# A change to a kernel

A Trainium2 kernel in raw Bass. Each change is traced through the code before it is run; then its result is given, and at the end why.

## The inputs

The reference program's inputs, by name, type and shape:

~~~text
x: float32 [16, 128, 128]
ctx_1024: float32 [16, 77, 128]
g_xattn: float32 [1]
g_ffn: float32 [1]
L0_xattn_Wq_c: float32 [128, 128]
L0_xattn_bq_c: float32 [128]
L0_xattn_Wk_s: float32 [128, 128]
L0_xattn_bk_s: float32 [128]
L0_xattn_Wv_s: float32 [128, 128]
L0_xattn_bv_s: float32 [128]
L0_xattn_Wq_s: float32 [128, 128]
L0_xattn_bq_s: float32 [128]
L0_xattn_Wk_c: float32 [128, 128]
L0_xattn_bk_c: float32 [128]
L0_xattn_Wv_c: float32 [128, 128]
L0_xattn_bv_c: float32 [128]
L0_xattn_Wg: float32 [128, 256]
L0_xattn_bg: float32 [128]
L0_ffn_gate_w: float32 [8, 128]
L0_ffn_gate_b: float32 [8]
L0_ffn_w0: float32 [8, 256, 128]
L0_ffn_b0: float32 [8, 256]
L0_ffn_w1: float32 [8, 256, 128]
L0_ffn_b1: float32 [8, 256]
L0_ffn_w2: float32 [8, 128, 256]
L0_ffn_b2: float32 [8, 128]
~~~

## The kernel

This version passes the check below. Parts that the changes do not touch are left out, as marked.

~~~python
from contextlib import ExitStack
import concourse.bass as bass
from concourse import mybir
F32 = mybir.dt.float32
F32R = mybir.dt.float32r
BF16 = mybir.dt.bfloat16
I32 = mybir.dt.int32
ALU = mybir.AluOpType
ACT = mybir.ActivationFunctionType
AX = mybir.AxisListType.X
B = 16
L = 128
D = 128
S = 77
E = 8
H = 256
G = 2
NG = B // G
NQ = NG // 2
T = B * L
SCALE = 1.0 / float(D) ** 0.5
EPS = 1e-5
FAR = 1.0e30
LIST = T + L
NBLK = 2 * T // L + E - 1
EARLY_G = 5
K = 12
NTAB = (NBLK + 3) // 4 * 4
REST = NBLK - K
AHEAD = 4
NW = 6
WROW = 2 * H + 4
IDLE = E - 1
ROW = D + 4
Y_ROWS = 2 * T + (E + IDLE) * L
NS = 8
PARTS = 4
XS_ROWS = E * LIST + IDLE * L
W_NAMES = ["Wq_c", "Wk_c", "Wk_s", "Wq_s", "Wv_s", "Wv_c", "WvT_s", "WvT_c", "WgT_1", "WgT_2"]
V_NAMES = ["bq_c", "bk_c", "bk_s", "bq_s", "bv_s", "bv_c", "bg", "g_x", "g_f"]
SETS = [(0, 2), (2, 8), (8, 16)]
N_PACK = len(W_NAMES) * D + len(V_NAMES) + 2 * E
FIRST_W = 4
N_FIRST = FIRST_W * D + len(V_NAMES) + 2 * E
C_ID, C_IT, C_LT, C_UT, C_EXP, C_BASE, C_JS, C_LIST = 0, 128, 256, 384, 392, 400, 408, 408 + NBLK
C_SEM = C_LIST + E
C_STEP = C_SEM + NS
C_NJS = C_STEP + 2
N_CONST = C_NJS + NBLK
def flamingo_kernel(nc, x, ctx_in, ctx_T, wpack, w01, w2, b2, consts, dests, pads, out):
    ys = nc.dram_tensor("y_rows", (Y_ROWS, D), F32).ap()
    xs = nc.dram_tensor("xs_lists", (XS_ROWS, ROW), F32).ap()
    stack = ExitStack()
    with stack:
        def sb(name, shape, dt=F32):
            return stack.enter_context(nc.sbuf_tensor(name, shape, dt))
        def sem(name):
            return stack.enter_context(nc.semaphore(name))
        x_res = sb("x_res", [128, B, D])
        c_in = sb("c_in", [S, B, D])
        cT = sb("cT", [128, B, S])
        pack = sb("pack", [128, N_PACK])
        cst = sb("cst", [128, N_CONST])
        dest = sb("dest", [128, B])
        pad = sb("pad", [128, E + IDLE, ROW])
        pad_i = sb("pad_i", [128, E + IDLE])
        W = {n: pack[:, o:o + D] for n, o in
             [(n, i * D) for i, n in enumerate(W_NAMES[:FIRST_W])]
             + [(n, N_FIRST + i * D) for i, n in enumerate(W_NAMES[FIRST_W:])]}
        V = {n: pack[:, FIRST_W * D + i:FIRST_W * D + i + 1] for i, n in enumerate(V_NAMES)}
        o = FIRST_W * D + len(V_NAMES)
        gate_wT, gate_bB = pack[:, o:o + E], pack[:, o + E:o + 2 * E]
        ident = cst[:, C_ID:C_ID + 128]
        interpT = cst[0:S, C_IT:C_IT + L]
        A1T = sb("A1T", [128, D])
        A2T = sb("A2T", [128, D])
        Wqk = sb("Wqk", [128, 2, D])
        shift = sb("shift", [128, 3, 2])
        AG1T = sb("AG1T", [128, D])
        AG2T = sb("AG2T", [128, D])
        vec = sb("vec", [128, 7])
        g1b, g2b, bth, tgx, tgf, half_p = (vec[:, i:i + 1] for i in range(6))
        lt16 = sb("lt16", [128, 128], BF16)
        one16 = sb("one16", [128, 128], BF16)
        ones = sb("ones", [128, 8])
        stat = sb("stat", [128, 2, B, 6])
        mv = sb("mv", [128, 2, B, 2])
        var = sb("var", [128, 2, B])
        rstd = sb("rstd", [128, 2, B])
        lnb = sb("lnb", [128, B])
        halfn = sb("halfn", [128, B // 2])
        mean_w = sb("mean_w", [128, 128])
        gate_c = sb("gate_c", [128, E])
        xln = sb("xln", [128, B, D])
        tT = sb("tT", [128, 2, G * L])
        Gs = sb("Gs", [128, 2, NG, G * S])
        nb = sb("nb", [128, NG, 2 * G])
        rs = sb("rs", [128, NG, 2 * G])
        rcp = sb("rcp", [128, NG, 2 * G])
        P1 = sb("P1", [128, 2, G, 128])
        P2 = sb("P2", [S, 2, G, 128])
        PT = sb("PT", [128, 2, 2, G, 128])
        TT = sb("TT", [128, 2, 2, G * L])
        s2c = sb("s2c", [128, 2, G * L])
        th = sb("th", [128, 2, G * L])
        dif = sb("dif", [128, 2, G * L])
        gd = sb("gd", [128, 2, G * L])
        mix = sb("mix", [128, 2, G * L])
        rows = sb("rows", [128, B, 2, ROW])
        x3T = sb("x3T", [128, 2, G * L])
        Q = 2 * G
        lg = sb("lg", [128, G, E])
        top = sb("top", [128, G, 8])
        idx = sb("idx", [128, G, 8], mybir.dt.uint32)
        gap = sb("gap", [128, NG, G, 2])
        lean = sb("lean", [128, NG, G, 2])
        late = sb("late", [128, G, 2])
        oh = sb("oh", [128, 2, G, E])
        hot = sb("hot", [128, NG + 1, G + 1, E], BF16)
        prod = sb("prod", [128, 2, G, E])
        pos = sb("pos", [128, NG, 2, G], I32)
        end_i = sb("end_i", [1, E], I32)
        nbk_i = sb("nbk_i", [E, 1], I32)
        nbk = sb("nbk", [E, 1])
        bcum = sb("bcum", [E, 1])
        bcum_row = sb("bcum_row", [1, E])
        full_i = sb("full_i", [E, 1], I32)
        full = sb("full", [E, 1])
        taken = sb("taken", [E, 3])
        cmp_e = sb("cmp_e", [E, K])
        before_e = sb("before_e", [E, 1])
        cmp = sb("cmp", [E, REST])
        chosen_e = sb("chosen_e", [E, REST])
        e_i = sb("e_i", [1, NTAB], I32)
        r_i = sb("r_i", [1, NTAB], I32)
        ends = sb("ends", [1, 2, NS])
        ends_n = sb("ends_n", [1, 2, NS], I32)
        ends_i = sb("ends_i", [1, 2 * NS], I32)
        yin = sb("yin", [128, 2, B, D])
        wb = sb("wb", [128, NW, WROW])
        w2_f = sb("w2_f", [128, E, 2, D])
        b2_B = sb("b2_B", [128, E, D])
        xb = sb("xb", [128, NBLK, ROW])
        xT = sb("xT", [128, 2, 128])
        sl = sb("sl", [128, 3, H])
        aT = sb("aT", [128, 3, H])
        yr = sb("yr", [128, 2, D])
        yb = sb("yb", [128, NBLK, D])
        bank = [stack.enter_context(nc.psum_tensor(f"bank{i}", [128, 512], F32)) for i in range(8)]
        s_pack, s_cst, s_dest, s_pad, s_w2, s_b2 = (sem("in_" + n) for n in "pack cst dest pad w2 b2".split())
        s_x = [sem(f"in_x{q}") for q in range(3)]
        s_c = [sem(f"in_c{h}") for h in range(2)]
        s_cT = [sem(f"in_cT{h}") for h in range(2)]
        s_setup = sem("setup_memsets")
        s_one = sem("ones_made")
        s_cen = sem("centred_weights")
        s_fold = sem("fold_products")
        s_folded = sem("folded_weights")
        s_var1, s_rstd1, s_lnb, s_xln = sem("var1"), sem("rstd1"), sem("ln_shift"), sem("xln")
        s_tp, s_tT, s_g, s_gs, s_sc = sem("xc_transposed"), sem("xc_T_in_sbuf"), sem("G_made"), sem("G_in_sbuf"), sem("scores")
        s_nb, s_exp, s_prob = sem("neg_max"), sem("exps"), sem("probs")
        s_pt, s_ptc, s_t, s_tt = sem("probs_T"), sem("probs_T_in_sbuf"), sem("t_products"), sem("t_in_sbuf")
        s_gatep, s_mixp, s_th, s_gate, s_mix, s_mT, s_x2 = sem("gate_products"), sem("mix_products"), sem("gate_tanh"), sem("s2c_in_sbuf"), sem("mix"), sem("mix_T"), sem("x2")
        s_var2, s_rstd2, s_rows = sem("var2"), sem("rstd2"), sem("rows_ready")
        s_x3p, s_x3T, s_lg = sem("x3_transposed"), sem("x3T_in_sbuf"), sem("logits")
        s_cntg = sem("group_counts")
        s_copy = sem("rows_copied")
        s_lgr = sem("logits_read")
        s_dst = sem("destinations_set")
        s_pack2 = sem("in_pack_rest")
        s_oh, s_rank, s_rkr, s_pos = sem("one_hots"), sem("ranks"), sem("ranks_read"), sem("positions")
        s_scat, s_scat2 = sem("early_scattered"), sem("rest_scattered")
        s_ecnt, s_etab, s_etabv, s_etable = sem("early_counts"), sem("early_table_products"), sem("early_table_steps"), sem("early_table_ready")
        s_cnt, s_end, s_padw = sem("counts"), sem("list_ends"), sem("pads_written")
        s_tab = sem("table_products")
        s_tabv = sem("table_steps")
        s_table = sem("tables_ready")
        s_padm = sem("pads_made")
        s_padz = sem("pads_zero")
        s_xb = [sem(f"block_in{b}") for b in range(NBLK)]
        s_wb = [sem(f"block_weights{b}") for b in range(NW)]
        s_f1, s_f2, s_f4, s_f5, s_f6, s_f9, s_f10 = (
            sem(n) for n in "blk_xT blk_xT_in_sbuf blk_h blk_silu blk_act blk_y blk_y_weighted".split())
        s_yr = sem("blk_y_biased")
        s_land = [sem(f"block_landed{b}") for b in range(NS)]
        s_ends = sem("ends_ready")
        s_yin = [sem(f"y_in{c}") for c in range(PARTS + 1)]
        s_fin, s_out = sem("final_rows"), sem("stored")
        s_gap, s_lean, s_wts = sem("logit_gaps"), sem("gap_tanh"), sem("choice_weights")
        s_v = sem("vector_step")
        s_gmean, s_gatec = sem("gate_means"), sem("gate_centred")
        s_a = sem("scalar_step")
        def step(do, g):
            if 0 <= g < NG:
                do(g)
        def once(do, now, *s):
            if now:
                do(*s)
        lg_ps = bank[7][:, 256:256 + G * E].rearrange("p (q e) -> p q e", q=G)
        rk_ps = bank[1][:, 416:416 + G * E]
        def four(table, engine, most):
            return nc.values_load_multi_w_load_instructions(
                table, engines=[engine], min_val=0, max_val=most,
                skip_runtime_bounds_check_because="the table's entries are made within these bounds")[1]
        def pad_writer(eng, engine):
            at = [None] * E
            def write_pad(e):
                if e % 4 == 0:
                    eng.wait_ge(s_end, 1)
                    at[e:e + 4] = four(end_i[0:1, e:e + 4], engine, (E - 1) * LIST + T)
                eng.dma_start(xs[bass.ds(at[e], L), :], pad[:, e, :]).then_inc(s_padw, 16)
            return write_pad
        def stage(do, j):
            if 0 <= j < NBLK:
                do(j)
# ... lines 216 to 220 left out
        def h_bank(j, h):
            return bank[2 + 2 * (j % 2) + h]
        @block.sync
        def _(sp):
            def load_x(n):
                b0, b1 = SETS[n]
                sp.dma_start(x_res[:, b0:b1, :], xv[:, b0:b1, :]).then_inc(s_x[n], 16)
            load_x(0)
            sp.dma_start(pack[:, 0:N_FIRST], wpack[:, 0:N_FIRST]).then_inc(s_pack, 16)
# ... lines 230 to 243 left out
            def least_16(name, values):
                held = [sp.alloc_register(f"{name}_{i}") for i in range(len(values))]
                for r, v in zip(held, values):
                    sp.reg_alu(r, v, 16, ALU.max)
                return held
            def load_weights(j):
                if j % 4 == 0:
                    expert[j:j + 4] = four(e_i[0:1, j:j + 4], mybir.EngineType.SP, E - 1)
                if j >= NW:
                    sp.wait_ge(s_f6, 2 * (j - NW + 1))
                sp.dma_start(wb[:, j % NW, :], w01[bass.ds(expert[j], 1), :, :].rearrange("a p n -> p (a n)")
                             ).then_inc(s_wb[j % NW], 16)
            def load_block(j):
                if j % 4 == 0:
                    first_row[j:j + 4] = four(r_i[0:1, j:j + 4], mybir.EngineType.SP, XS_ROWS - L)
                sp.dma_start(xb[:, j, :], xs[bass.ds(first_row[j], L), :]).then_inc(s_xb[j], 16)
            first_row = [None] * NTAB
            sp.wait_ge(s_etable, 1)
            for j in range(NW):
                load_weights(j)
            sp.wait_ge(s_scat, 16 * 2 * G * EARLY_G)
            for j in range(K):
                load_block(j)
# ... lines 267 to 275 left out
            sp.wait_ge(s_padw, 16 * (E + 1))
            sp.wait_ge(s_scat2, 16 * 2 * G * (NG - EARLY_G))
            for j in range(K, K + 4):
                load_block(j)
            landed_least = [[None] * NS, [None] * NS]
            def read_least(part):
                for b in range(0, NS, 4):
                    at = part * NS + b
                    landed_least[part][b:b + 4] = least_16(f"landed_{at}", four(ends_i[0:1, at:at + 4], mybir.EngineType.SP, 16 * NBLK))
# ... lines 285 to 291 left out
            def wait_landed(part):
                for b in range(NS):
                    sp.wait_ge(s_land[b], landed_least[part][b])
# ... lines 295 to 300 left out
            for c in range(PARTS):
                b0, b1 = c * B // PARTS, (c + 1) * B // PARTS
                sp.wait_ge(s_fin, c + 1)
                sp.dma_start(ov[:, b0:b1, :], x_res[:, b0:b1, :]).then_inc(s_out, 16)
            for b in range(NS):
                sp.wait_ge(s_land[b], 16 * len(range(b, NBLK, NS)))
            sp.wait_ge(s_out, 16 * PARTS)
        @block.gpsimd
        def _(pool):
# ... lines 310 to 318 left out
            def Lpw(n):
                b0, b1 = SETS[n]
                pool.wait_ge(s_var1, n + 1)
                pool.tensor_tensor(rstd[:, 0, b0:b1], var[:, 0, b0:b1], halfn[:, 0:b1 - b0], ALU.pow).then_inc(s_rstd1, 1)
            def Dpw(g):
                pool.wait_ge(s_var2, g + 1)
                pool.tensor_tensor(rstd[:, 1, G * g:G * g + G], var[:, 1, G * g:G * g + G], halfn[:, 0:G],
                                   ALU.pow).then_inc(s_rstd2, 1)
            def scatter_row(j, k):
                def scatter_batch(g):
                    if (j, k) == (0, 0):
                        if g == 0:
                            pool.wait_ge(s_dst, 1)
                        pool.wait_ge(s_pos, g + 1)
                        pool.wait_ge(s_copy, g + 1)
                        pool.wait_ge(s_wts, g + 1)
                    pool.indirect_dma_start(
                        xs, bass.IndirectOffsetOnAxis(ap=pos[:, g, k, j:j + 1], axis=0),
                        rows[:, G * g + j, k, :], None).then_inc(s_scat if g < EARLY_G else s_scat2, 16)
                return scatter_batch
            pool.memset(pad[:, :, :], 0.0).then_inc(s_padz, 1)
# ... lines 340 to 342 left out
            def SC(g):
                for j in range(G):
                    for k in range(2):
                        scatter_row(j, k)(g)
# ... lines 347 to 360 left out
        def _(act):
# ... lines 362 to 364 left out
            act.wait_ge(s_cst, 16)
            act.activation(lt16[:, :], cst[:, C_LT:C_LT + 128], ACT.Copy).then_inc(s_folded, 1)
            act.wait_ge(s_pack, 16)
            act.activation(tgx, V["g_x"], ACT.Tanh).then_inc(s_folded, 1)
            act.activation(tgf, V["g_f"], ACT.Tanh).then_inc(s_folded, 1)
            act.wait_ge(s_folded, 3)
            act.activation(half_p, tgf, ACT.Copy, scale=0.5).then_inc(s_folded, 1)
            act.wait_ge(s_fold, 1)
            for i, dst in enumerate((A1T, A2T)):
                act.activation(dst[:, :], bank[4][:, i * D:i * D + D], ACT.Copy).then_inc(s_folded, 1)
            act.wait_ge(s_fold, 2)
            for i, dst in enumerate((g1b, g2b)):
                act.activation(dst, bank[2][:, i:i + 1], ACT.Copy).then_inc(s_folded, 1)
            act.wait_ge(s_setup, 6)
            def Lap(g):
                act.wait_ge(s_lnb, 1 if g == 0 else 2 if g < 4 else 3)
                for j in range(G * g, G * g + G):
                    ins = act.activation(xln[:, j, :], x_res[:, j, :], ACT.Identity, bias=lnb[:, j:j + 1],
                                         scale=rstd[:, 0, j:j + 1])
                ins.then_inc(s_xln, 1)
            def copy_gate():
                act.wait_ge(s_fold, 3)
                for i, dst in enumerate((AG1T, AG2T)):
                    act.activation(dst[:, :], bank[5][:, i * D:i * D + D], ACT.Copy).then_inc(s_folded, 1)
                act.activation(bth, bank[6][:, 0:1], ACT.Copy, scale=0.5).then_inc(s_folded, 1)
            def A2(g):
                act.wait_ge(s_tp, g + 1)
                if g >= 2:
                    act.wait_ge(s_sc, g - 1)
                act.activation(tT[:, g % 2, :], bank[0][:, 0:G * L], ACT.Identity, bias=ones[:, 0:1]).then_inc(s_tT, 1)
            def A4(g):
                act.wait_ge(s_g, g + 1)
                if g == 0:
                    act.wait_ge(s_folded, 8)
                for n, b in enumerate((g1b, g2b)):
                    ins = act.activation(Gs[:, n, g, :], bank[1][:, n * G * S:(n + 1) * G * S], ACT.Identity, bias=b)
                ins.then_inc(s_gs, 1)
            def B2(g):
                p = g % 2
                act.wait_ge(s_nb, g + 1)
                if g >= 2:
                    act.wait_ge(s_pt, g - 1)
                for j in range(G):
                    act.activation(P1[:, p, j, 0:S], bank[2][:, j * S:j * S + S], ACT.Exp, bias=nb[:, g, j:j + 1],
                                   scale=-1.0, accum_out=rs[:, g, j:j + 1])
                for j in range(G):
                    ins = act.activation(P2[:, p, j, :], bank[2][0:S, 256 + j * L:256 + j * L + L], ACT.Exp,
                                         bias=nb[0:S, g, G + j:G + j + 1], scale=-1.0,
                                         accum_out=rs[0:S, g, G + j:G + j + 1])
                ins.then_inc(s_exp, 1)
            def B5(g):
                act.wait_ge(s_pt, g + 1)
                if g >= 2:
                    act.wait_ge(s_t, g - 1)
                act.activation(PT[:, g % 2, :, :, :].rearrange("p a b c -> p (a b c)"), bank[3][:, :],
                               ACT.Copy).then_inc(s_ptc, 1)
            def B7(g):
                act.wait_ge(s_t, g + 1)
                if g >= 2:
                    act.wait_ge(s_mixp, g - 1)
                act.activation(TT[:, g % 2, :, :].rearrange("p a b -> p (a b)"), bank[4][:, :], ACT.Copy).then_inc(s_tt, 1)
            def C2t(g):
                p = g % 2
                act.wait_ge(s_gatep, g + 1)
                if g >= 2:
                    act.wait_ge(s_mix, g - 1)
                if g == 0:
                    act.wait_ge(s_folded, 11)
                act.activation(th[:, p, :], bank[6][:, 0:256], ACT.Tanh, bias=bth, scale=0.5).then_inc(s_th, 1)
            def C2s(g):
                p = g % 2
                act.wait_ge(s_mixp, g + 1)
                if g >= 2:
                    act.wait_ge(s_mix, g - 1)
                act.activation(s2c[:, p, :], bank[5][:, 256:512], ACT.Identity, bias=V["bv_c"]).then_inc(s_gate, 1)
            def Dcp(g):
                act.wait_ge(s_rows, g + 1)
                act.activation(rows[:, G * g:G * g + G, 1, 0:D], rows[:, G * g:G * g + G, 0, 0:D], ACT.Copy).then_inc(s_copy, 1)
            def D5(g):
                act.wait_ge(s_x3p, g + 1)
                if g >= 2:
                    act.wait_ge(s_lg, g - 1)
                act.activation(x3T[:, g % 2, :], bank[7][:, 0:256], ACT.Copy).then_inc(s_x3T, 1)
            def Wth(g):
                act.wait_ge(s_gap, g + 1)
                act.activation(lean[:, g, :, :], gap[:, g, :, :], ACT.Tanh, scale=0.5).then_inc(s_lean, 1)
            for i in range(NG + 2):
                step(A4, 2 * i - 1)
                step(Lap, i)
                step(Wth, i - 4)
                once(copy_gate, i == 2)
                step(B7, i - 2)
                step(B2, i - 1)
                step(A4, 2 * i)
                step(C2s, i - 2)
                step(D5, i - 3)
                step(Dcp, i - 4)
                step(A2, i)
                step(C2t, i - 2)
                step(B5, i - 1)
            def F2(j):
                act.wait_ge(s_f1, j + 1)
                act.activation(xT[:, j % 2, :], bank[0][:, 0:128], ACT.Copy).then_inc(s_f2, 1)
            def F5(j):
                for h in range(2):
                    act.wait_ge(s_f4, 2 * j + h + 1)
                    act.activation(sl[:, j % 3, h * 128:h * 128 + 128], h_bank(j, h)[:, 128:256],
                                   ACT.Silu, bias=wb[:, j % NW, 2 * H + 2 + h:2 * H + 3 + h]).then_inc(s_f5, 1)
            last = NG - 1
            act.preload_act_table(ACT.Silu)
            Wth(last - 1)
            D5(last)
            Dcp(last - 1)
            F2(0)
            Wth(last)
            F2(1)
            Dcp(last)
            F5(0)
            F2(2)
            for k in range(0, NBLK):
                stage(F5, k + 1)
                stage(F2, k + 3)
        @block.vector
        def _(dve):
            def link(ins):
                did("link", ins)
                after("link")
            at = {}
            def did(name, ins, signal=s_v):
                counted[signal] = counted.get(signal, 0) + 1
                ins.then_inc(signal, 1)
                at[name] = (signal, counted[signal])
            counted = {}
            def after(name):
                dve.wait_ge(*at[name])
            def batches(g):
                return range(G * g, G * g + G)
            def LSt(n):
                b0, b1 = SETS[n]
                dve.wait_ge(s_x[n], 16)
                for j in range(b0, b1):
                    ins = dve.bn_stats(stat[:, 0, j, :], x_res[:, j, :])
                did(("stats1", n), ins)
                after(("stats1", n))
                for j in range(b0, b1):
                    ins = dve.bn_aggr(mv[:, 0, j, :], stat[:, 0, j, :])
                did(("mean_var1", n), ins)
                after(("mean_var1", n))
                dve.tensor_scalar(var[:, 0, b0:b1], mv[:, 0, b0:b1, 1], EPS, None, ALU.add).then_inc(s_var1, 1)
            def Lnb(n):
                b0, b1 = SETS[n]
                dve.wait_ge(s_rstd1, n + 1)
                dve.scalar_tensor_tensor(lnb[:, b0:b1], mv[:, 0, b0:b1, 0], -1.0, rstd[:, 0, b0:b1],
                                         ALU.mult, ALU.mult).then_inc(s_lnb, 1)
            def B1(g):
                dve.wait_ge(s_sc, g + 1)
                dve.tensor_reduce(nb[:, g, 0:G], bank[2][:, 0:G * S].rearrange("p (g s) -> p g s", g=G), AX, ALU.min)
                dve.tensor_reduce(nb[0:S, g, G:2 * G], bank[2][0:S, 256:512].rearrange("p (g s) -> p g s", g=G),
                                  AX, ALU.min).then_inc(s_nb, 1)
            def B3a(g):
                dve.wait_ge(s_exp, g + 1)
                did("inverse", dve.reciprocal(rcp[:, g, :], rs[:, g, :]))
            def B3b(g):
                p = g % 2
                after("inverse")
                dve.tensor_tensor(P1[:, p, :, 0:S], P1[:, p, :, 0:S],
                                  rcp[:, g, 0:G].rearrange("p (j a) -> p j a", a=1).to_broadcast([128, G, S]), ALU.mult)
                dve.tensor_tensor(P2[:, p, :, :], P2[:, p, :, :],
                                  rcp[0:S, g, G:2 * G].rearrange("p (j a) -> p j a", a=1).to_broadcast([S, G, L]),
                                  ALU.mult).then_inc(s_prob, 1)
            def C3a(g):
                p = g % 2
                dve.wait_ge(s_gate, g + 1)
                did("dif", dve.scalar_tensor_tensor(dif[:, p, :], bank[5][:, 0:256], V["bv_s"], s2c[:, p, :],
                                                    ALU.add, ALU.subtract))
            def C3b(g):
                p = g % 2
                after("dif")
                dve.wait_ge(s_th, g + 1)
                did("gd", dve.scalar_tensor_tensor(gd[:, p, :], th[:, p, :], 1.0, dif[:, p, :], ALU.add, ALU.mult))
            def C3c(g):
                p = g % 2
                after("gd")
                if g >= 2:
                    dve.wait_ge(s_mT, g - 1)
                dve.scalar_tensor_tensor(mix[:, p, :], gd[:, p, :], 0.5, s2c[:, p, :],
                                         ALU.mult, ALU.add).then_inc(s_mix, 1)
            def C5(g):
                dve.wait_ge(s_mT, g + 1)
                xg = x_res[:, G * g:G * g + G, :].rearrange("p b d -> p (b d)")
                did(("x2", g), dve.scalar_tensor_tensor(xg, bank[6][:, 256:512], tgx, xg, ALU.mult, ALU.add), s_x2)
            def Dst(g):
                after(("x2", g))
                for j in batches(g):
                    ins = dve.bn_stats(stat[:, 1, j, :], x_res[:, j, :])
                did("stats2", ins)
            def Dag(g):
                after("stats2")
                for j in batches(g):
                    ins = dve.bn_aggr(mv[:, 1, j, :], stat[:, 1, j, :])
                did("mean_var2", ins)
            def Dva(g):
                after("mean_var2")
                dve.tensor_scalar(var[:, 1, G * g:G * g + G], mv[:, 1, G * g:G * g + G, 1], EPS, None,
                                  ALU.add).then_inc(s_var2, 1)
            def Dap(g):
                dve.wait_ge(s_rstd2, g + 1)
                for j in batches(g):
                    ins = dve.tensor_scalar(rows[:, j, 0, 0:D], x_res[:, j, :], mv[:, 1, j, 0:1],
                                            rstd[:, 1, j:j + 1], ALU.subtract, ALU.mult)
                ins.then_inc(s_rows, 1)
            def batch_spread(v):
                return v.rearrange("p (q a) -> p q a", a=1).to_broadcast([128, G, E])
            def Rlog(g):
                dve.wait_ge(s_lg, g + 1)
                dve.wait_ge(s_rstd2, g + 1)
                for j in range(G):
                    ins = dve.scalar_tensor_tensor(lg[:, j, :], lg_ps[:, j, :], rstd[:, 1, G * g + j:G * g + j + 1], gate_bB,
                                                   ALU.mult, ALU.add)
                did("logits", ins, s_lgr)
            def other(v):
                return v[:, :, 1::-1]
            def both_choices(v):
                return v.rearrange("p (b a) -> p b a", a=1).to_broadcast([128, G, 2])
            def Rmax(g):
                after("logits")
                for j in range(G):
                    ins = dve.max(top[:, j, :], lg[:, j, :])
                did("largest", ins)
            def Ridx(g):
                after("largest")
                for j in range(G):
                    ins = dve.max_index(idx[:, j, :], top[:, j, :], lg[:, j, :])
                did("index", ins)
            def Roh(g):
                after("index")
                chosen = idx[:, :, 0:2].rearrange("p j (k a) -> p k j a", a=1).to_broadcast([128, 2, G, E])
                experts = cst[:, C_EXP:C_EXP + E].rearrange("p (a b e) -> p a b e", a=1, b=1).to_broadcast([128, 2, G, E])
                did("onehot", dve.tensor_tensor(oh[:, :, :, :], experts, chosen, ALU.is_equal))
            def Rlate(g):
                did("late", dve.tensor_tensor(late[:, :, :], idx[:, :, 0:2], other(idx), ALU.is_gt))
            def Rdest(g):
                after("late")
                dve.scalar_tensor_tensor(rows[:, G * g:G * g + G, :, D:D + 1].bitcast(I32).rearrange("p b k a -> p b (k a)"),
                                         late[:, :, :], float(T), both_choices(dest[:, G * g:G * g + G]),
                                         ALU.mult, ALU.add)
            def Rboth(g):
                after("onehot")
                did("both", dve.tensor_tensor(hot[:, g, 0:G, :], oh[:, 0, :, :], oh[:, 1, :, :], ALU.add), s_oh)
            def Rcount(g):
                after("both")
                after("counts")
                with nc.allow_low_precision(reason="whole numbers below 256"):
                    did("counts", dve.tensor_reduce(hot[:, g + 1, G, :], hot[:, g, :, :].rearrange("p q e -> p e q"),
                                                    AX, ALU.add), s_cntg)
            def Rplace(g):
                dve.wait_ge(s_rank, g + 1)
                ranks = rk_ps.rearrange("p (a x) -> p a x", a=1).to_broadcast([128, 2, G * E])
                did("place", dve.tensor_tensor(prod[:, :, :, :].rearrange("p k q e -> p k (q e)"),
                                               oh[:, :, :, :].rearrange("p k q e -> p k (q e)"), ranks, ALU.mult), s_rkr)
            def Rpos(g):
                after("place")
                with nc.allow_low_precision(reason="whole numbers below 2**24, summed in float32"):
                    dve.tensor_reduce(pos[:, g, :, :], prod[:, :, :, :], AX, ALU.add).then_inc(s_pos, 1)
            def Wgap(g):
                after("largest")
                dve.tensor_tensor(gap[:, g, :, :], top[:, :, 0:2], other(top), ALU.subtract).then_inc(s_gap, 1)
            def Wrows(g):
                dve.wait_ge(s_lean, g + 1)
                if g == 0:
                    dve.wait_ge(s_folded, 4)
                dve.tensor_scalar(rows[:, G * g:G * g + G, :, D + 1:D + 2].rearrange("p b k a -> p b (k a)"),
                                  lean[:, g, :, :], half_p, half_p, ALU.mult, ALU.add).then_inc(s_wts, 1)
            dve.wait_ge(s_setup, 6)
            def centre_weights():
                dve.wait_ge(s_pack, 16)
                link(dve.tensor_reduce(shift[:, 0, :], pack[:, 0:2 * D].rearrange("p (w d) -> p w d", w=2), AX, ALU.add))
                link(dve.tensor_tensor(shift[:, 1, :], pack[:, FIRST_W * D:FIRST_W * D + 2], shift[:, 0, :], ALU.subtract))
                link(dve.tensor_scalar(shift[:, 2, :], shift[:, 1, :], 1.0 / D, None, ALU.mult))
                for n, w in enumerate(("Wq_c", "Wk_c")):
                    ins = dve.tensor_scalar(Wqk[:, n, :], W[w], shift[:, 2, n:n + 1], -SCALE, ALU.add, ALU.mult)
                ins.then_inc(s_cen, 1)
            def centre_gate():
                dve.wait_ge(s_gmean, 1)
                dve.tensor_tensor(gate_c[:, :], gate_wT, bank[7][:, 320:320 + E], ALU.add).then_inc(s_gatec, 1)
            def set_destinations():
                dve.wait_ge(s_cst, 16)
                did("counts", dve.tensor_copy(hot[:, 0, G, :], cst[:, C_BASE:C_BASE + E]))
                dve.wait_ge(s_dest, 16)
                for k in range(2):
                    ins = dve.memset(rows[:, :, k, D + 2:ROW], 0.0)
                ins.then_inc(s_dst, 1)
            def early_counts():
                dve.wait_ge(s_ecnt, 1)
                link(dve.tensor_scalar(full_i[:, :], bank[0][0:E, 128:129], 1.0 / L, -0.498, ALU.mult, ALU.add))
                dve.tensor_scalar(full[:, :], full_i[:, :], cst[0:E, C_LIST:C_LIST + 1], None, ALU.subtract).then_inc(s_etabv, 1)
            def early_experts():
                dve.wait_ge(s_etab, 1)
                dve.wait_ge(s_etabv, 1)
                dve.tensor_scalar(taken[:, 0:1], bank[0][0:E, 129:130], float(K), None, ALU.min)
                link(dve.tensor_tensor(taken[:, 1:2], bank[0][0:E, 129:130], full[:, :], ALU.subtract))
                dve.scalar_tensor_tensor(taken[:, 2:3], taken[:, 1:2], float(K), taken[:, 0:1], ALU.min, ALU.subtract)
                dve.tensor_scalar(cmp_e[:, :], cst[0:E, C_JS:C_JS + K], taken[:, 0:1], None, ALU.is_ge).then_inc(s_etabv, 1)
            def early_rows():
                dve.wait_ge(s_etab, 2)
                dve.tensor_scalar(e_i[:, 0:K], bank[0][0:1, 144:144 + K], E - 1.0, None, ALU.min)
                dve.tensor_scalar(r_i[:, 0:K], bank[0][0:1, 144 + K:144 + 2 * K], float(L), None, ALU.mult).then_inc(s_etable, 1)
            LSt(0)
            centre_weights()
            Lnb(0)
            LSt(1)
            for i in range(1, NG + 3):
                once(early_experts, i == EARLY_G + 4)
                step(C3a, i - 3)
                step(Rlog, i - 4)
                once(early_rows, i == EARLY_G + 4)
                step(Rmax, i - 4)
                step(C3b, i - 3)
                step(Ridx, i - 4)
                once(LSt, i == 2, 2)
                step(Wgap, i - 4)
                step(C3c, i - 3)
                step(Roh, i - 4)
                step(B1, i - 1)
                step(Rboth, i - 4)
                step(Dap, i - 4)
                step(C5, i - 3)
                step(Rcount, i - 4)
                once(Lnb, i == 1, 1)
                once(Lnb, i == 2, 2)
                if i == 1:
                    centre_gate()
                    set_destinations()
                step(Rlate, i - 4)
                step(Dst, i - 3)
                step(Rplace, i - 4)
                step(Rdest, i - 4)
                step(Dag, i - 3)
                step(Wrows, i - 4)
                step(Dva, i - 3)
                step(B3a, i - 1)
                step(Rpos, i - 4)
                once(early_counts, i == EARLY_G + 3)
                step(B3b, i - 1)
            def table_counts():
                dve.wait_ge(s_cnt, 1)
                dve.tensor_copy(end_i[:, :], bank[1][0:1, 8:8 + E]).then_inc(s_end, 1)
                link(dve.tensor_scalar(nbk_i[:, :], bank[1][0:E, 0:1], 1.0 / L, (L - 1.0) / L - 0.498, ALU.mult, ALU.add))
                dve.scalar_tensor_tensor(nbk[:, :], nbk_i[:, :], cst[0:E, C_LIST:C_LIST + 1], taken[:, 2:3],
                                         ALU.subtract, ALU.add).then_inc(s_tabv, 1)
            def table_experts():
                dve.wait_ge(s_tab, 1)
                dve.wait_ge(s_tabv, 1)
                dve.tensor_copy(bcum_row[:, :], bank[1][0:1, 100:100 + E])
                dve.tensor_copy(bcum[:, :], bank[1][0:E, 1:2])
                link(dve.tensor_tensor(before_e[:, :], bank[1][0:E, 1:2], nbk[:, :], ALU.subtract))
                link(dve.tensor_scalar(cmp[:, :], cst[0:E, C_JS:C_JS + REST], bcum[:, 0:1], None, ALU.is_ge))
                dve.scalar_tensor_tensor(chosen_e[:, :], cst[0:E, C_JS:C_JS + REST], before_e[:, 0:1], cmp[:, :],
                                         ALU.is_ge, ALU.subtract).then_inc(s_tabv, 1)
            def table_rows():
                dve.wait_ge(s_tab, 2)
                dve.tensor_scalar(e_i[:, K:NBLK], bank[1][0:1, 16:16 + REST], E - 1.0, None, ALU.min)
                dve.tensor_scalar(r_i[:, K:NBLK], bank[1][0:1, 16 + REST:16 + 2 * REST], -float(L), None,
                                  ALU.mult).then_inc(s_table, 1)
            def table_ends():
                for part, e in enumerate((E - 2, E - 1)):
                    ins = dve.tensor_scalar(ends[:, part, :], cst[0:1, C_SEM:C_SEM + NS], bcum_row[:, e:e + 1], None, ALU.add)
                link(ins)
                link(dve.tensor_scalar(ends_n[:, :, :], ends[:, :, :], 1.0 / NS, (NS - 1.0) / NS - 0.498, ALU.mult, ALU.add))
                dve.tensor_scalar(ends_i[:, :].rearrange("p (a b) -> p a b", a=2), ends_n[:, :, :], 16.0, None,
                                  ALU.mult).then_inc(s_ends, 1)
            dve.wait_ge(s_b2, 16)
            expert = [None] * NTAB
            def load_expert(j):
                if j % 4 == 0:
                    expert[j:j + 4] = four(e_i[0:1, j:j + 4], mybir.EngineType.DVE, E - 1)
            def F6(j):
                for h in range(2):
                    dve.wait_ge(s_f5, 2 * j + h + 1)
                    dve.scalar_tensor_tensor(aT[:, j % 3, h * 128:h * 128 + 128],
                                             h_bank(j, h)[:, 0:128],
                                             wb[:, j % NW, 2 * H + h:2 * H + h + 1],
                                             sl[:, j % 3, h * 128:h * 128 + 128], ALU.add, ALU.mult).then_inc(s_f6, 1)
            def F10a(j):
                b2e = b2_B[:, bass.ds(expert[j], 1), :].rearrange("p a d -> p (a d)")
                dve.wait_ge(s_f9, j + 1)
                dve.tensor_tensor(yr[:, j % 2, :], bank[6 + j % 2][:, 0:D], b2e, ALU.add).then_inc(s_yr, 1)
            def F10b(j):
                dve.wait_ge(s_yr, j + 1)
                dve.tensor_scalar(yb[:, j, :], yr[:, j % 2, :], xb[:, j, D + 1:D + 2], None,
                                  ALU.mult).then_inc(s_f10, 1)
            last = NG - 1
            Rlog(last)
            Rmax(last)
            Ridx(last)
            Wgap(last)
            Roh(last)
            Rboth(last)
            Dap(last)
            Rcount(last)
            Rlate(last)
            Rplace(last)
            Rdest(last)
            Wrows(last)
            Rpos(last)
            F6(0)
            table_counts()
            for k in range(1, NBLK + 2):
                stage(load_expert, k - 1)
                stage(F10a, k - 2)
                stage(F6, k)
                stage(F10b, k - 2)
                once(table_experts, k == 1)
                once(table_rows, k == 3)
                once(table_ends, k == 5)
            dve.wait_ge(s_yin[PARTS], 16)
            for c in range(PARTS):
                b0, b1 = c * B // PARTS, (c + 1) * B // PARTS
                ins = dve.tensor_tensor(x_res[:, b0:b1, :], x_res[:, b0:b1, :], yin[:, 0, b0:b1, :], ALU.add)
                did(("early", c), ins)
            for c in range(PARTS):
                b0, b1 = c * B // PARTS, (c + 1) * B // PARTS
                after(("early", c))
                dve.wait_ge(s_yin[c], 16)
                dve.tensor_tensor(x_res[:, b0:b1, :], x_res[:, b0:b1, :], yin[:, 1, b0:b1, :], ALU.add).then_inc(s_fin, 1)
        @block.tensor
        def _(pe):
            def idle_products(n, b=7):
                for _ in range(n):
                    pe.matmul(bank[b][:, 0:128], one16[:, :], one16[:, :], start=True, stop=True)
            pe.wait_ge(s_one, 1)
            idle_products(60)
            pe.wait_ge(s_cen, 1)
            Wq2, Wk2 = Wqk[:, 0, :], Wqk[:, 1, :]
            pe.matmul(bank[4][:, 0:D], W["Wk_s"], Wq2, start=True, stop=True)
            pe.matmul(bank[4][:, D:2 * D], W["Wq_s"], Wk2, start=True, stop=True).then_inc(s_fold, 1)
            for i, (a, b) in enumerate(((Wq2, V["bk_s"]), (Wk2, V["bq_s"]))):
                ins = pe.matmul(bank[2][:, i:i + 1], a, b, start=True, stop=True)
            ins.then_inc(s_fold, 1)
            pe.wait_ge(s_setup, 6)
            pe.matmul(bank[7][:, 320:320 + E], mean_w[:, :], gate_wT, start=True, stop=True).then_inc(s_gmean, 1)
            idle_products(16, 3)
            def fold_gate():
                pe.wait_ge(s_pack2, 16)
                pe.matmul(bank[5][:, 0:D], W["Wv_s"], W["WgT_1"], start=True, stop=True)
                pe.matmul(bank[5][:, D:2 * D], W["Wv_c"], W["WgT_2"], start=True, stop=True)
                pe.matmul(bank[6][:, 0:1], W["WgT_1"], V["bv_s"], start=True, stop=False)
                pe.matmul(bank[6][:, 0:1], W["WgT_2"], V["bv_c"], start=False, stop=False)
                pe.matmul(bank[6][:, 0:1], ident, V["bg"], start=False, stop=True).then_inc(s_fold, 1)
            def A1(g):
                if g == 0:
                    pe.wait_ge(s_cst, 16)
                if g >= 1:
                    pe.wait_ge(s_tT, g)
                pe.wait_ge(s_xln, g + 1)
                for j in range(G):
                    ins = pe.transpose(bank[0][:, j * L:j * L + L], xln[:, G * g + j, :], ident)
                ins.then_inc(s_tp, 1)
            def A3(g):
                if g == 0:
                    pe.wait_ge(s_folded, 6)
                pe.wait_ge(s_cT[0 if g < 2 else 1], 16)
                if g >= 1:
                    pe.wait_ge(s_gs, g)
                cTg = cT[:, G * g:G * g + G, :].rearrange("p b s -> p (b s)")
                pe.matmul(bank[1][:, 0:G * S], A1T[:, :], cTg, start=True, stop=True)
                pe.matmul(bank[1][:, G * S:2 * G * S], A2T[:, :], cTg, start=True, stop=True).then_inc(s_g, 1)
# ... lines 832 to 846 left out
            def B4(g):
                p = g % 2
                pe.wait_ge(s_prob, g + 1)
                if g >= 1:
                    pe.wait_ge(s_ptc, g)
                for j in range(G):
                    pe.transpose(bank[3][:, j * L:j * L + L], P1[:, p, j, :], ident)
                for j in range(G):
                    ins = pe.matmul(bank[3][:, 256 + j * L:256 + j * L + L], P2[:, p, j, :], interpT, start=True, stop=True)
                ins.then_inc(s_pt, 1)
            def B6(g):
                p = g % 2
                pe.wait_ge(s_ptc, g + 1)
                pe.wait_ge(s_c[0 if g < 2 else 1], 16)
                if g >= 1:
                    pe.wait_ge(s_tt, g)
                for j in range(G):
                    pe.matmul(bank[4][:, j * L:j * L + L], c_in[:, G * g + j, :], PT[0:S, p, 0, j, :], start=True, stop=True)
                for j in range(G):
                    ins = pe.matmul(bank[4][:, 256 + j * L:256 + j * L + L], xln[:, G * g + j, :], PT[:, p, 1, j, :],
                                    start=True, stop=True)
                ins.then_inc(s_t, 1)
            def C1a(g):
                p = g % 2
                if g == 0:
                    pe.wait_ge(s_folded, 11)
                pe.wait_ge(s_tt, g + 1)
                if g >= 1:
                    pe.wait_ge(s_x2, g)
                pe.matmul(bank[6][:, 0:256], AG1T[:, :], TT[:, p, 0, :], start=True, stop=False)
                pe.matmul(bank[6][:, 0:256], AG2T[:, :], TT[:, p, 1, :], start=False, stop=True).then_inc(s_gatep, 1)
            def C1b(g):
                p = g % 2
                pe.wait_ge(s_tt, g + 1)
                if g == 0:
                    pe.wait_ge(s_folded, 11)
                if g >= 1:
                    pe.wait_ge(s_mix, g)
                pe.matmul(bank[5][:, 0:256], W["WvT_s"], TT[:, p, 0, :], start=True, stop=True)
                pe.matmul(bank[5][:, 256:512], W["WvT_c"], TT[:, p, 1, :], start=True, stop=True).then_inc(s_mixp, 1)
            def C4(g):
                p = g % 2
                pe.wait_ge(s_mix, g + 1)
                for j in range(G):
                    ins = pe.transpose(bank[6][:, 256 + j * L:256 + j * L + L], mix[:, p, j * L:j * L + L], ident)
                ins.then_inc(s_mT, 1)
            def D4(g):
                pe.wait_ge(s_x2, g + 1)
                if g == 0:
                    pe.wait_ge(s_gatec, 1)
                if g >= 1:
                    pe.wait_ge(s_x3T, g)
                    pe.wait_ge(s_lgr, g)
                for j in range(G):
                    ins = pe.transpose(bank[7][:, j * L:j * L + L], x_res[:, G * g + j, :], ident)
                ins.then_inc(s_x3p, 1)
            def D6(g):
                p = g % 2
                pe.wait_ge(s_x3T, g + 1)
                for j in range(G):
                    ins = pe.matmul(lg_ps[:, j, :], x3T[:, p, j * L:j * L + L], gate_c[:, :], start=True, stop=True)
                ins.then_inc(s_lg, 1)
            def R2(g):
# ... lines 910 to 917 left out
                R = rk_ps.rearrange("p (q e) -> p q e", q=G)
                pe.matmul(R, one16[:, :], hot[:, g, G:G + 1, :].to_broadcast([128, G, E]),
                          start=True, stop=False, skip_group_check=True)
                for j in range(G - 1):
                    pe.matmul(R[:, j + 1:G, :], one16[:, :], hot[:, g, j:j + 1, :].to_broadcast([128, G - 1 - j, E]),
                              start=False, stop=False, skip_group_check=True)
                pe.matmul(R, lt16[:, :], hot[:, g, 0:G, :], start=False, stop=True, skip_group_check=True).then_inc(s_rank, 1)
            def early_count_products():
                pe.wait_ge(s_cntg, EARLY_G)
                pe.wait_ge(s_tT, NG)
                pe.matmul(bank[0][0:E, 128:129], hot[:, EARLY_G, G, :], one16[:, 0:1], start=True, stop=True).then_inc(s_ecnt, 1)
            def early_sums():
                pe.wait_ge(s_etabv, 1)
                pe.matmul(bank[0][0:E, 129:130], cst[0:E, C_UT:C_UT + E], full[:, :], start=True, stop=True).then_inc(s_etab, 1)
            def early_table_products():
                pe.wait_ge(s_etabv, 2)
                pe.matmul(bank[0][0:1, 144:144 + K], ones[0:E, 0:1], cmp_e[:, :], start=True, stop=True)
                at = bank[0][0:1, 144 + K:144 + 2 * K]
                pe.matmul(at, ones[0:1, 0:1], cst[0:1, C_JS:C_JS + K], start=True, stop=False)
                pe.matmul(at, cst[0:E, C_STEP:C_STEP + 1], cmp_e[:, :], start=False, stop=False)
                pe.matmul(at, taken[:, 2:3], cmp_e[:, :], start=False, stop=True).then_inc(s_etab, 1)
            def sums():
                pe.wait_ge(s_tabv, 1)
                pe.wait_ge(s_end, 1)
                pe.matmul(bank[1][0:E, 1:2], cst[0:E, C_UT:C_UT + E], nbk[:, :], start=True, stop=True)
                pe.matmul(bank[1][0:1, 100:100 + E], nbk[:, :], cst[0:E, C_UT:C_UT + E], start=True, stop=True).then_inc(s_tab, 1)
            def table_products():
                pe.wait_ge(s_tabv, 2)
                pe.matmul(bank[1][0:1, 16:16 + REST], ones[0:E, 0:1], cmp[:, :], start=True, stop=True)
                at = bank[1][0:1, 16 + REST:16 + 2 * REST]
                pe.matmul(at, ones[0:1, 0:1], cst[0:1, C_NJS:C_NJS + REST], start=True, stop=False)
                pe.matmul(at, cst[0:E, C_STEP + 1:C_STEP + 2], cmp[:, :], start=False, stop=False)
                pe.matmul(at, nbk[:, :], cmp[:, :], start=False, stop=False)
                pe.matmul(at, taken[:, 2:3], chosen_e[:, :], start=False, stop=True).then_inc(s_tab, 1)
            for i in range(NG + 3):
                once(fold_gate, i == 2)
                once(early_count_products, i == EARLY_G + 4)
                step(D4, i - 4)
                step(C1a, i - 3)
                step(A3, 2 * i - 1)
                once(idle_products, i == 2, 16, 3)
                once(early_sums, i == EARLY_G + 4)
                step(D6, i - 4)
                step(B4, i - 2)
                once(idle_products, i == 1, 16, 3)
                step(A5, i - 1)
                once(early_table_products, i == EARLY_G + 4)
                step(B6, i - 2)
                step(C4, i - 3)
# ... lines 967 to 972 left out
            def load_expert(j):
                if j == K:
                    pe.wait_ge(s_table, 1)
                if j % 4 == 0:
                    expert[j:j + 4] = four(e_i[0:1, j:j + 4], mybir.EngineType.PE, E - 1)
            def F1(j):
                pe.wait_ge(s_xb[j], 16)
                if j >= 1:
                    pe.wait_ge(s_f2, j)
                pe.transpose(bank[0][:, 0:128], xb[:, j, 0:D], ident).then_inc(s_f1, 1)
            def F4(j):
                pe.wait_ge(s_wb[j % NW], 16 * (j // NW + 1))
                pe.wait_ge(s_f2, j + 1)
                if j >= 2:
                    pe.wait_ge(s_f6, 2 * j - 2)
                for h in range(2):
                    for n in (1, 0):
                        w = wb[:, j % NW, n * H + h * 128:n * H + h * 128 + 128]
                        ins = pe.matmul(h_bank(j, h)[:, n * 128:n * 128 + 128], w, xT[:, j % 2, :], start=True, stop=True)
                    ins.then_inc(s_f4, 1)
            def F9(j):
                e = bass.ds(expert[j], 1)
                if j == 0:
                    pe.wait_ge(s_w2, 16)
                if j >= 2:
                    pe.wait_ge(s_yr, j - 1)
                for h in range(2):
                    pe.wait_ge(s_f6, 2 * j + h + 1)
                    ins = pe.matmul(bank[6 + j % 2][:, 0:D], aT[:, j % 3, h * 128:h * 128 + 128],
                                    w2_f[:, e, h, :].rearrange("p a n -> p (a n)"), start=(h == 0), stop=(h == 1))
                ins.then_inc(s_f9, 1)
            def counts():
                pe.wait_ge(s_cntg, NG)
                pe.wait_ge(s_rkr, NG)
                pe.matmul(bank[1][0:E, 0:1], hot[:, NG, G, :], one16[:, 0:1], start=True, stop=True)
                pe.matmul(bank[1][0:1, 8:8 + E], one16[:, 0:1], hot[:, NG, G, :], start=True, stop=True).then_inc(s_cnt, 1)
            last = NG - 1
            D4(last)
            D6(last)
            F1(0)
            F1(1)
            F4(0)
            R2(last)
            F1(2)
            counts()
# ... lines 1018 to 1024 left out
def kernel(**inputs):
# ... lines 1026 to 1030 left out
    def xa(n):
        return a["L0_xattn_" + n]
    def col(v):
        return np.broadcast_to(v.reshape(-1, 1), (128, 1))
# ... lines 1035 to 1067 left out
    for name, v in feeds.items():
        v = np.ascontiguousarray(v)
        arrays[f"in_{name}"] = v
        args.append(nc.dram_tensor(f"in_{name}", v.shape, mybir.dt.from_np(v.dtype), kind="ExternalInput").ap())
    out = nc.dram_tensor("out", (B, L, D), F32, kind="ExternalOutput").ap()
# ... lines 1073 to 1076 left out
~~~

## The check

Each version is built for the chip and then run in the instruction-level simulator with its race detector on. The run must end, and the outputs must be finite and agree with the reference within bounds. A version can fail by a data race, a semaphore race, a deadlock, NaN or inf, wrong values, a read of memory that it has not written, or a refusal by the build. The simulator fills memory that was never written with NaN and refuses most reads of bytes that still belong to an earlier tile.

## Change 1, to the kernel above

~~~diff
--- before.py
+++ after.py
@@ -23,8 +23,8 @@
 FAR = 1.0e30
 LIST = T + L
 NBLK = 2 * T // L + E - 1
-EARLY_G = 5
-K = 12
+EARLY_G = 4
+K = 8
 NTAB = (NBLK + 3) // 4 * 4
 REST = NBLK - K
 AHEAD = 4
~~~

### Trace

1. The diff has one hunk with two constants.
   - `EARLY_G` goes 5 -> 4. It touches the s_scat/s_scat2 split and wait totals, `hot[:, EARLY_G, G, :]`, the s_cntg wait, and the trips of `early_counts`, `early_experts`, `early_rows`, `early_count_products`, `early_sums` and `early_table_products`.
   - `K` goes 12 -> 8. It touches the widths of cmp_e, cmp and chosen_e, the bank[0] and bank[1] table columns, the e_i/r_i split, the block loads and the PE wait on s_table.

2. Sizes. NBLK = 32 + 7 = 39, so REST goes 27 -> 31 and NTAB stays 40. Bank[0] tables take columns 144..151 and 152..159. Bank[1] tables take 16..46 and 47..77, below the row at 100 and the ranks at 416. Each matmul stays inside one 2 KiB bank. K = 8 is a multiple of 4, so the reads of `four` at j = 0, 4 are early and 8 starts the rest. SBUF growth is a few dozen bytes. Closed.

3. Are eight full blocks always available after four groups? Rows: 4 groups * 2 batches * 128 * 2 choices = 2048. Eight experts leave at most 8 * 127 = 1016 in partial blocks, so 1032 rows are in full blocks, which forces at least 9. Eight are covered. Before: 2560 - 1016 = 1544, at least 13 for 12. Values hold.

4. Scatter counts. `s_scat` reaches 16 * 4 * 4 = 256, and the wait is 16 * 2 * G * 4 = 256. `s_scat2` reaches 16 * 4 * 4 = 256, and its wait is 256. Consistent. C_SEM's contents, which must follow K, are made in left-out host lines; nothing is concluded from them.

5. Counts read. `Rcount(3)` writes `hot[:, 4, G, :]` and brings s_cntg to 4. The product waits `s_cntg, EARLY_G` = 4 and reads hot[:, 4]. Right slot, ordered.

6. Where does the early product now sit on PE? `once(early_count_products, i == EARLY_G + 4)` moves from i = 9 to i = 8. It stands before `step(D4, i - 4)`, so at i = 8 it comes before D4(4). It holds `pe.wait_ge(s_tT, NG)`, i.e. s_tT >= 8, a value untouched by the change.

7. Who brings s_tT to 8? Only A2 increments it, once per group, so the eighth is A2(7). ACT runs `step(A2, i)` at i = 7. In the same trip, before it, stand Lap(7), Wth(3), B7(5), B2(6), C2s(5), `step(D5, i - 3)` = D5(4), and Dcp(3).

8. What does D5(4) need? `act.wait_ge(s_x3p, g + 1)` gives s_x3p >= 5. D4 is what increments s_x3p, once per call. PE trips: i = 4 D4(0), i = 5 D4(1), i = 6 D4(2), i = 7 D4(3), giving 4 before trip 8. The fifth is D4(4), in trip i = 8, behind the early product.

9. The cycle by hand: PE at i = 8 waits s_tT >= 8, while ACT has finished A2(6), so s_tT is at most 7. ACT at i = 7 waits in D5(4) for s_x3p >= 5, while it stands at 4. Each engine's sequence of waits is taken in program order, and the Trainium skill on PSUM describes the ScalarE queue as strict FIFO, so A2(7) cannot pass D5(4). PE's reorder window, per the TensorE page, pulls only weight loads ahead; its matmuls stay in program order, so D4(4) does not pass.

10. Could a left-out PE line supply the fifth increment? Lines 967 to 972 are partly the tail of the loop. The printed schedule already calls D4(0..6) in trips 4..10 and `D4(last)` afterwards, eight groups in all, so an extra call would repeat a group. On the ACT side D5(0..6) run in trips 3..9 and D5(7) later, matching this count.

11. Does the same reading give a cycle before the change? With EARLY_G = 5 the product is at PE i = 9. D4(4) is issued at i = 8, D5(4) passes, A2(7) follows, and s_tT reaches 8. ACT at i = 8 may then wait in D5(5) for D4(5) at PE i = 9, but A2(7) is already behind it. No cycle, and the reading is consistent with the passing code.

12. The other moved pieces: DVE's early_counts at i = 7 waits s_ecnt, which never comes, so DVE also stops before B3b(6). Early_experts and early_rows at i = 8 follow it. SP stays at `sp.wait_ge(s_etable, 1)`. These are consequences of the same stall.

13. Weighing: shapes, banks, block availability and scatter totals hold. The PE/ACT cycle uses semaphore counts alone, independent of timing and data, and comes before any early table exists. The forecast is a deadlock with PE on s_tT and ACT on s_x3p.

Verdict before the run: it deadlocks (chance of passing: 3 in 100).

### Result

The version deadlocked.

~~~text
DeadlockException: Deadlock detected!
simulate(): machine quiescent with 11 timeline(s) still parked — deadlock:
  Core 0: ACT waits for PE, PE waits for ACT.
  Core 0: ACT is stuck at I-1387 (EventSemaphore, just before kernel.py:447): x3_transposed (Sem144) is 4 and must be >= 5. PE I-3336 (Matmult, kernel.py:901) would add 1, but comes 3 instructions after I-3331, where PE is stuck; 3 more instructions would add to it.
  Core 0: PE is stuck at I-3331 (Matmult, kernel.py:928): xc_T_in_sbuf (Sem123) is 7 and must be >= 8. ACT I-1393 (Activation, kernel.py:394) would add 1, but comes 4 instructions after I-1387, where ACT is stuck.
  Core 0: PL is stuck at I-903 (EventSemaphore, just before kernel.py:335): rows_copied (Sem148) is 3 and must be >= 4. ACT I-1390 (Activation, kernel.py:442) would add 1, but comes 2 instructions after I-1387, where ACT is stuck; 4 more instructions would add to it.
  Core 0: DVE is stuck at I-2023 (TensorScalarPtr, kernel.py:659): early_counts (Sem158) is 0 and must be >= 1. PE I-3331 (Matmul
~~~

## Trying a fix

Steps 6 to 9 found it: ACT at kernel.py:447 needs x3_transposed 5 and has 4; PE at kernel.py:928 needs xc_T_in_sbuf 8 and has 7. `D4(4)` must precede the early product, whose bank[0] wait must stay.

~~~diff
--- before.py
+++ after.py
@@ -952,6 +952,6 @@
             for i in range(NG + 3):
                 once(fold_gate, i == 2)
+                step(D4, i - 4)
                 once(early_count_products, i == EARLY_G + 4)
-                step(D4, i - 4)
                 step(C1a, i - 3)
                 step(A3, 2 * i - 1)
~~~

`D4(4)` needs `C5(4)`, `D5(3)` and `Rlog(3)`, all ahead of the stall, so D5(4) and then A2(7) pass and s_tT reaches 8. DVE then leaves `early_counts`, and `B3b(6)` frees `B4(6)` behind `early_sums`. The wait on the last reader of bank[0] stays. The remaining risk lies in left-out lines: the Pool order, the host constants that follow K, and the block schedule with eight early blocks. Chance of passing: 83 in 100.

The patched version passed the check.

The run confirms the cause and bears out `K = 8` with the left-out lines as they stand; the patched version was not run on a chip. The patch cures the fault: both new constants and the wait on `s_tT` stay. It gives up only having the early count product ahead of `D4(4)` in trip 8. Another place, untested, is ACT's loop, with `step(A2, i)` put before `step(D5, i - 3)`. That would break the same cycle with `D4(4)` still behind the product, so "`D4(4)` must precede the early product" holds only while ACT's order stays as it is.

## Why change 1 failed

A wait may stand in an engine's order only where the work that meets it does not depend on something that the same engine issues later. The rule comes from the code's semaphore counts and the skill pages on engine queues. With `EARLY_G = 5` these lines were protected because the product came a trip after `D4(4)`. A chip would hang too (not run).

The trace in hindsight. The real cause was reached. Steps 7 to 9 decided it, and step 11 explains why the passing kernel is free of the cycle.

Step 2 is false in "SBUF growth is a few dozen bytes": `cmp_e` loses 4 float32 columns while `cmp` and `chosen_e` gain 4 each, so the sizes of these tensors grow by a net 16 bytes per partition.

Step 10 rested partly on left-out lines; the message settles it, since `x3_transposed` stood at 4. Step 4 left the host's constants open, and the first run ended before the tables; the patched version passed with `K = 8`, which bears them out for the check's inputs. The stall of SP at `s_etable` in step 12 is likely; the printed part of the message does not list SP. No second fault showed.

To carry over. When a constant that selects a loop trip changes, place the moved call among its neighbours in that trip and check whether its semaphore wait, here one fixed at the last group's count, depends on work that the same engine issues only after it.
